# A change to a kernel

A Trainium2 kernel in Tile. Each change is traced through the code before it is run; then its result is given, and at the end why.

## The inputs

From the reference program:

~~~python
kernel_name = 'mk_metaformer_d2_conv_nchw128_e9d46f'
~~~

The reference program's inputs, by name, type and shape:

~~~text
x: float32 [4, 128, 64, 64]
L0_conv_Wq: float32 [128, 128]
L0_conv_bq: float32 [128]
L0_conv_Wk: float32 [128, 128]
L0_conv_bk: float32 [128]
L0_conv_Wv: float32 [128, 128]
L0_conv_bv: float32 [128]
L0_conv_Wo: float32 [128, 128]
L0_conv_bo: float32 [128]
L0_conv_off_dw_w: float32 [32, 1, 7, 7]
L0_conv_off_dw_b: float32 [32]
L0_conv_ln_w: float32 [32]
L0_conv_ln_b: float32 [32]
L0_conv_off_pw_w: float32 [2, 32]
L0_conv_rpe_w: float32 [128, 1, 3, 3]
L0_conv_rpe_b: float32 [128]
L0_ffn_W: float32 [128, 128]
L0_ffn_V: float32 [128, 128]
L0_ffn_gamma: float32 [128]
L0_ffn_beta: float32 [128]
L1_conv_W_in: float32 [8, 128, 512]
L1_conv_conv_w: float32 [8, 256, 4]
L1_conv_conv_b: float32 [8, 256]
L1_conv_W_xproj: float32 [8, 256, 40]
L1_conv_W_dt: float32 [8, 8, 256]
L1_conv_b_dt: float32 [8, 256]
L1_conv_A_log: float32 [8, 256, 16]
L1_conv_D_skip: float32 [8, 256]
L1_conv_W_out: float32 [8, 256, 128]
L1_conv_rms_w: float32 [8, 128]
L1_ffn_gate_w: float32 [64, 128]
L1_ffn_gate_b: float32 [64]
L1_ffn_weight1: float32 [64, 129, 512]
L1_ffn_weight2: float32 [64, 513, 128]
~~~

## The kernel

This version passes the check below. Parts that the changes do not touch are left out, as marked.

~~~python
from contextlib import ExitStack
import concourse.bass as bass
import concourse.tile as tile
from concourse import mybir
from concourse._compat import with_exitstack
from concourse.masks import make_identity
F32 = mybir.dt.float32
AF = mybir.ActivationFunctionType
ALU = mybir.AluOpType
AX = mybir.AxisListType
EXP_LN = "natural_log_exp_and_others"
PSUM = bass.MemoryType.PSUM
DRAM = bass.MemoryType.DRAM
P = 128
B = 4
H = W = 64
L = H * W
G = 4
HD = P // G
K = 7
BLK = 512
ROWS = BLK // W
NBLK = L // BLK
TC = 16
KR, KC = ROWS + K - 1, TC + K - 1
NKEY = KR * KC
CH_ROWS = (5, 5, 4)
CHK = CH_ROWS[0] * KC
NPAD = len(CH_ROWS) * CHK
DEPTH = 8
NH = 2
DI = NH * P
# ... lines 33 to 42 stand in the diff
RT = 128
V_BQ, V_BK, V_BV, V_BO, V_DWB, V_LNW, V_LNB, V_RPEB, V_GAMMA, V_BETA, V_GATEB, V_N = range(12)
class Ops:
    def __init__(self, nc, const):
        self.nc = nc
        self.ident = const.tile([P, P], F32, name="ident")
        make_identity(nc, self.ident)
        self.avg = const.tile([P, P], F32, name="avg")
        nc.vector.memset(self.avg, 1.0 / P)
        self.one = const.tile([P, 1], F32, name="one")
        nc.vector.memset(self.one, 1.0)
        self.eps5 = const.tile([P, 1], F32, name="eps5")
        nc.vector.memset(self.eps5, 1e-5)
        self.eps6 = const.tile([P, 1], F32, name="eps6")
        nc.vector.memset(self.eps6, 1e-6)
    def rstd(self, out, var, eps):
        self.nc.scalar.activation(out, var, AF.Ln, bias=eps)
        self.nc.scalar.activation(out, out, AF.Exp, scale=-0.5)
    def norm(self, out, x, n, avg, eps, work, psum, tag="mm"):
        nc = self.nc
        mean = psum.tile([P, n], F32, tag=tag, name="mean")
        nc.tensor.matmul(mean, avg, x, start=True, stop=True)
        xm = work.tile([P, n], F32, tag="xm", name="xm")
        nc.vector.tensor_tensor(xm, x, mean, ALU.subtract)
        sq = work.tile([P, n], F32, tag="sq", name="sq")
        nc.gpsimd.tensor_tensor(sq, xm, xm, ALU.mult)
        var = psum.tile([P, n], F32, tag=tag, name="var")
        nc.tensor.matmul(var, avg, sq, start=True, stop=True)
        r = work.tile([P, n], F32, tag="rstd", name="rstd")
        self.rstd(r, var, eps)
        shape = list(out.shape)
        if len(shape) == 3:
            xm = xm.rearrange("p (a b) -> p a b", a=shape[1])
            r = r.rearrange("p (a b) -> p a b", a=shape[1])
        nc.gpsimd.tensor_tensor(out, xm, r, ALU.mult)
def rows(ap, a=ROWS):
    return ap.rearrange("p (a b) -> p a b", a=a)
def conv_layer(tc, ops, I, x1_d, wx_d, stats):
    nc = tc.nc
    with ExitStack() as ctx:
        c = ctx.enter_context(tc.tile_pool(name="l0c", bufs=1))
        big = ctx.enter_context(tc.tile_pool(name="l0big", bufs=1))
        w = ctx.enter_context(tc.tile_pool(name="l0w", bufs=2))
        ps = ctx.enter_context(tc.tile_pool(name="l0ps", bufs=3, space=PSUM))
        ps_l = ctx.enter_context(tc.tile_pool(name="l0psl", bufs=2, space=PSUM))
        ps_t = ctx.enter_context(tc.tile_pool(name="l0pst", bufs=2, space=PSUM))
        ps_a = ctx.enter_context(tc.tile_pool(name="l0psa", bufs=1, space=PSUM))
        vec = c.tile([P, V_N], F32, name="vec")
        nc.sync.dma_start(out=vec, in_=I["vec"])
        proj = c.tile([P, 5, P], F32, name="proj")
        nc.sync.dma_start(out=proj, in_=I["proj"])
        wq, wk, wv, wo, wf = (proj[:, i, :] for i in range(5))
        dww = c.tile([P, K * K], F32, name="dww")
        nc.sync.dma_start(out=dww, in_=I["dw"])
        rpe = c.tile([P, 9], F32, name="rpe")
        nc.sync.dma_start(out=rpe, in_=I["rpe"])
        offw = c.tile([P, 2, P], F32, name="offw")
        nc.sync.dma_start(out=offw, in_=I["offw"])
        mask = c.tile([P, 9, NKEY], F32, name="mask")
        nc.sync.dma_start(out=mask, in_=I["mask"])
# ... lines 103 to 109 left out
        for t in range(9):
            nc.vector.tensor_scalar(rwo[:, t, :], wo, rpe[:, t : t + 1], None, ALU.mult)
# ... lines 112 to 115 left out
        scale = HD**-0.5
        for b in range(B):
# ... lines 118 to 120 left out
            qp = big.tile([P, H + 6, W + 6], F32, tag="qp", name="qp", bufs=2)
# ... lines 122 to 128 left out
            for i in range(NBLK):
                r = i * ROWS
                xb = w.tile([P, BLK], F32, tag="xb", name="xb")
                nc.sync.dma_start(out=xb, in_=I["x"][:, b, i * BLK : (i + 1) * BLK])
                ops.norm(xn[:, r : r + ROWS, 0:W], xb, BLK, ops.avg, ops.eps6, w, ps)
                pq = ps.tile([P, BLK], F32, tag="mm", name="pq")
                nc.tensor.matmul(rows(pq), wq, xn[:, r : r + ROWS, 0:W], start=True, stop=True)
                nc.scalar.activation(
                    qp[:, r + 3 : r + 3 + ROWS, 3 : W + 3], rows(pq), AF.Identity, bias=col(V_BQ)
                )
                nc.vector.tensor_scalar(
# ... lines 140 to 143 left out
                    ALU.add,
                )
            for i in range(NBLK):
                r = i * ROWS
                acc = w.tile([P, BLK], F32, tag="acc", name="acc")
                nc.vector.tensor_scalar(
                    rows(acc), qp[:, r : r + ROWS, 0:W], dww[:, 0:1], col(V_DWB), ALU.mult, ALU.add
                )
                for t in range(1, K * K):
                    dy, dx = divmod(t, K)
                    nc.vector.scalar_tensor_tensor(
# ... lines 155 to 158 left out
                        ALU.mult,
                        ALU.add,
                    )
                on = w.tile([P, BLK], F32, tag="on", name="on")
                ops.norm(on, acc, BLK, gavg, ops.eps6, w, ps)
                nc.scalar.activation(on, on, AF.Gelu, bias=col(V_LNB), scale=col(V_LNW))
                frac = []
                for ax in range(2):
                    po = ps.tile([P, BLK], F32, tag="mm", name="po")
                    nc.tensor.matmul(po, offw[:, ax, :], on, start=True, stop=True)
                    f = w.tile([P, BLK], F32, tag=f"frac{ax}", name="f")
                    nc.scalar.activation(f, po, AF.Tanh)
                    nc.gpsimd.tensor_scalar(f, f, 0.5, 0.5, ALU.mult, ALU.add)
# ... lines 172 to 174 left out
                for dy, eng in ((0, nc.gpsimd), (1, nc.vector)):
# ... lines 176 to 178 left out
                    eng.tensor_tensor(rows(t), right, left, ALU.subtract)
                    eng.tensor_tensor(rows(t), rows(t), fx, ALU.mult)
                    eng.tensor_tensor(rows(t), rows(t), left, ALU.add)
# ... lines 182 to 192 left out
            for i in range(NBLK):
# ... lines 194 to 196 left out
                for j in range(W // TC):
# ... lines 198 to 211 left out
                    last = CH_ROWS[2] * KC
# ... lines 213 to 216 left out
                    for g in range(G):
# ... lines 218 to 226 left out
                        lg = w.tile([P, NKEY], F32, tag="lg", name="lg")
                        nc.vector.tensor_tensor(lg, pl, mask[:, m, :], ALU.add)
                        nc.vector.tensor_reduce(
                            top[:, g : g + 1], lg, AX.X, ALU.max, negate=True
                        )
                        nc.gpsimd.tensor_scalar(
                            top[:, g : g + 1], top[:, g : g + 1], scale, None, ALU.mult
# ... lines 234 to 236 left out
                        nc.scalar.activation(
                            ex[:, 0:NKEY],
                            lg,
                            AF.Exp,
                            bias=top[:, g : g + 1],
                            scale=scale,
                            accum_out=tot[:, g : g + 1],
                        )
                        pt = ps_t.tile([P, 3, P], F32, tag="tr", name="pt")
                        for n in range(3):
                            nc.tensor.transpose(
                                pt[:CHK, n, :], ex[:, n * CHK : (n + 1) * CHK], ops.ident
                            )
                        at = w.tile([P, 3, P], F32, tag="at", name="at")
                        nc.scalar.copy(at[:CHK], pt[:CHK])
                        for n, nr in enumerate(CH_ROWS):
                            nc.tensor.matmul(
                                pa[:, ch],
                                at[: nr * KC, n, :],
# ... lines 256 to 261 left out
                    nc.vector.tensor_tensor(
                        att.rearrange("p (g d) -> p g d", g=G),
                        pa.rearrange("p (g d) -> p g d", g=G),
                        tot.unsqueeze(2).to_broadcast([P, G, HD]),
                        ALU.mult,
                    )
                    pt = ps_t.tile([P, 3, P], F32, tag="tr", name="pt")
                    nc.tensor.transpose(pt[:, 0, :], att, ops.ident)
                    nc.vector.tensor_scalar(
                        sblk[:, :, j * TC : (j + 1) * TC],
                        pt[:, 0, :].rearrange("p (a b) -> p a b", a=ROWS),
                        col(V_RPEB),
                        None,
                        ALU.add,
                    )
                po = ps.tile([P, BLK], F32, tag="mm", name="po")
                nc.tensor.matmul(
                    po, wo, sblk.rearrange("p a b -> p (a b)"), start=True, stop=False
                )
                for t in range(9):
                    dy, dx = divmod(t, 3)
                    nc.tensor.matmul(
                        rows(po),
# ... lines 285 to 289 left out
                here = (slice(None), b, slice(i * BLK, (i + 1) * BLK))
                xr = w.tile([P, BLK], F32, tag="xb", name="xr")
                nc.sync.dma_start(out=xr, in_=I["x"][here])
                x1 = w.tile([P, BLK], F32, tag="x1", name="x1")
                nc.vector.scalar_tensor_tensor(x1, po, col(V_BO), xr, ALU.add, ALU.add)
                nc.sync.dma_start(out=x1_d[here], in_=x1)
                tn = w.tile([P, BLK], F32, tag="on", name="tn")
                ops.norm(tn, x1, BLK, ops.avg, ops.eps5, w, ps)
                pw = ps.tile([P, BLK], F32, tag="mm", name="pw")
                nc.tensor.matmul(pw, wf, tn, start=True, stop=True)
                wx = w.tile([P, BLK], F32, tag="wx", name="wx")
                nc.scalar.copy(wx, pw)
                nc.vector.bn_stats(stats[:, b * NBLK + i, :], wx)
                nc.sync.dma_start(out=wx_d[here], in_=wx)
def recurrence(tc, ops, I, stats, wx_d, x1_d, x2_d):
    nc = tc.nc
    with ExitStack() as ctx:
        c = ctx.enter_context(tc.tile_pool(name="rc", bufs=1))
        w = ctx.enter_context(tc.tile_pool(name="rw", bufs=3))
        ps = ctx.enter_context(tc.tile_pool(name="rps", bufs=2, space=PSUM))
        vt = c.tile([P, P], F32, name="vt")
        nc.sync.dma_start(out=vt, in_=I["V"])
        vec = c.tile([P, V_N], F32, name="vec")
        nc.sync.dma_start(out=vec, in_=I["vec"])
        mv = c.tile([P, 2], F32, name="mv")
        nc.vector.bn_aggr(mv, stats.rearrange("p n s -> p (n s)"))
        sc = c.tile([P, 1], F32, name="sc")
        ops.rstd(sc, mv[:, 1:2], ops.eps5)
        nc.vector.tensor_tensor(sc, sc, vec[:, V_GAMMA : V_GAMMA + 1], ALU.mult)
        sh = c.tile([P, 1], F32, name="sh")
        nc.vector.tensor_tensor(sh, mv[:, 0:1], sc, ALU.mult)
        nc.vector.tensor_tensor(sh, vec[:, V_BETA : V_BETA + 1], sh, ALU.subtract)
        y0 = c.tile([P, B], F32, name="y0")
        nc.vector.memset(y0, 0.0)
        before = y0
        for n in range(L // RT):
            here = (slice(None), slice(None), slice(n * RT, (n + 1) * RT))
            wx = w.tile([P, B, RT], F32, tag="wx", name="wx")
            nc.sync.dma_start(out=wx, in_=wx_d[here])
            x1 = w.tile([P, B, RT], F32, tag="x1", name="x1")
            nc.sync.dma_start(out=x1, in_=x1_d[here])
            nc.vector.tensor_scalar(wx, wx, sc, sh, ALU.mult, ALU.add)
            p = ps.tile([P, RT, B], F32, tag="p", name="p")
            nc.tensor.matmul(
                p, ops.ident, wx.rearrange("p b t -> p t b"), start=True, stop=False,
                skip_group_check=True,
            )
            y = w.tile([P, RT, B], F32, tag="y", name="y")
            for t in range(RT):
                nc.tensor.matmul(
                    p[:, t, :], vt, before, start=False, stop=True, skip_group_check=True
                )
                nc.scalar.activation(y[:, t, :], p[:, t, :], AF.Sigmoid)
                before = y[:, t, :]
            nc.gpsimd.tensor_tensor(x1, x1, y.rearrange("p t b -> p b t"), ALU.add)
            nc.sync.dma_start(out=x2_d[here], in_=x1)
W_CONV, W_D, W_MADE = 0, DC * DI, DC * DI + NH * P
W_Z, W_X, W_DT, W_OUT, W_GIVEN = 0, DI, DI + NH * P, 2 * DI + NH * P, 2 * DI + 2 * NH * P
def mamba_weights(tc, ops, I, made_d):
    nc = tc.nc
    with tc.tile_pool(name="mw", bufs=2) as w:
        skip = w.tile([P, DEPTH, NH], F32, name="skip", bufs=1)
        nc.sync.dma_start(out=skip, in_=I["m_skip"])
        for l in range(DEPTH):
            wi = w.tile([P, DI], F32, tag="wi", name="wi")
            nc.sync.dma_start(out=wi, in_=I["m_in"][l])
            taps = w.tile([P, DC, DI], F32, tag="taps", name="taps")
            nc.sync.dma_start(out=taps, in_=I["m_taps"][l].partition_broadcast(P))
            made = w.tile([P, W_MADE], F32, tag="made", name="made")
            for t in range(DC):
                nc.gpsimd.tensor_tensor(
                    made[:, W_CONV + t * DI : W_CONV + (t + 1) * DI], wi, taps[:, t, :], ALU.mult
                )
            for h in range(NH):
                nc.vector.tensor_scalar(
                    made[:, W_D + h * P : W_D + (h + 1) * P],
                    ops.ident,
                    skip[:, l, h : h + 1],
                    None,
# ... lines 369 to 386 stand in the diff
        nc.sync.dma_start(out=bdt, in_=I["m_bdt"])
        rmsw = c.tile([P, DEPTH], F32, name="rmsw")
        nc.sync.dma_start(out=rmsw, in_=I["m_rms"])
        A = c.tile([P, DEPTH, NH, NS], F32, name="A")
# ... lines 391 to 557 stand in the diff
    with ExitStack() as ctx:
        c = ctx.enter_context(tc.tile_pool(name="ec", bufs=1))
        big = ctx.enter_context(tc.tile_pool(name="eb", bufs=1))
        w = ctx.enter_context(tc.tile_pool(name="ew", bufs=2))
        wt = ctx.enter_context(tc.tile_pool(name="ewt", bufs=4))
        ps = ctx.enter_context(tc.tile_pool(name="eps", bufs=4, space=PSUM))
        ps_t = ctx.enter_context(tc.tile_pool(name="epst", bufs=2, space=PSUM))
        gate = c.tile([P, 2, P], F32, name="gate")
        nc.sync.dma_start(out=gate, in_=I["gate"])
        vec = c.tile([P, V_N], F32, name="vec")
        nc.sync.dma_start(out=vec, in_=I["vec"])
        b1 = c.tile([P, NHC, E], F32, name="b1")
        nc.sync.dma_start(out=b1, in_=I["b1"])
        b2 = c.tile([P, E], F32, name="b2")
        nc.sync.dma_start(out=b2, in_=I["b2"])
        pooled = c.tile([P, E, B], F32, name="pooled")
        picks = [big.tile([P, L], F32, name=f"pick{i}") for i in range(B // 2)]
        for pr in range(B // 2):
            lg = big.tile([P, L], F32, tag="lg", name="lg")
            tok = [big.tile([P, NT, P], F32, tag=f"tok{i}", name="tok") for i in range(2)]
            for i in range(NBLK):
                pg = ps.tile([P, BLK], F32, tag="pg", name="pg", bufs=2)
                for k in range(2):
                    x3 = w.tile([P, BLK], F32, tag="x3", name="x3")
                    nc.sync.dma_start(
                        out=x3, in_=x3_d[:, 2 * pr + k, i * BLK : (i + 1) * BLK]
                    )
                    t = w.tile([P, BLK], F32, tag="t", name="t")
                    ops.norm(t, x3, BLK, ops.avg, ops.eps5, w, ps, tag="mm")
                    nc.tensor.matmul(pg, gate[:, k, :], t, start=k == 0, stop=k == 1)
                    pt = ps_t.tile([P, 4, P], F32, tag="pt", name="pt")
                    for n in range(4):
                        nc.tensor.transpose(pt[:, n, :], t[:, n * P : (n + 1) * P], ops.ident)
                    nc.scalar.copy(tok[k][:, 4 * i : 4 * i + 4, :], pt)
                nc.vector.tensor_scalar(
                    lg[:, i * BLK : (i + 1) * BLK], pg, vec[:, V_GATEB : V_GATEB + 1], None, ALU.add
                )
            top = w.tile([P, 8], F32, tag="top", name="top")
            nc.vector.max(out=top, in_=lg)
            neg = w.tile([P, 1], F32, tag="neg", name="neg")
            nc.vector.tensor_scalar(neg, top[:, 0:1], -1.0, None, ALU.mult)
            tot = w.tile([P, 1], F32, tag="tot", name="tot")
            nc.scalar.activation(lg, lg, AF.Exp, bias=neg, accum_out=tot)
            nc.vector.reciprocal(tot, tot)
            nc.vector.tensor_scalar(lg, lg, tot, None, ALU.mult)
            best = w.tile([P, 8], F32, tag="best", name="best")
            nc.vector.max(out=best, in_=lg)
            rest = big.tile([P, L], F32, tag="rest", name="rest")
            nc.vector.match_replace(out=rest, in_to_replace=best, in_values=lg, imm_value=0.0)
            nc.gpsimd.tensor_tensor(picks[pr], lg, rest, ALU.subtract)
            pk = big.tile([P, NT, P], F32, tag="pk", name="pk")
            for q in range(NT // 4):
                pt = ps_t.tile([P, 4, P], F32, tag="pt", name="pt")
                for n in range(4):
                    o = (4 * q + n) * P
                    nc.tensor.transpose(pt[:, n, :], picks[pr][:, o : o + P], ops.ident)
                nc.scalar.copy(pk[:, 4 * q : 4 * q + 4, :], pt)
            for k in range(2):
                pp = ps.tile([P, E], F32, tag="mm", name="pp")
# ... lines 617 to 622 left out
        ohT = c.tile([P, B, E], F32, name="ohT")
        NE = 16
        for q in range(E // NE):
            ph = ps.tile([P, NE, NHC, B], F32, tag="mm", name="ph")
            for n in range(NE):
                e = q * NE + n
                w1 = wt.tile([P, HID], F32, tag="w1", name="w1")
                nc.sync.dma_start(out=w1, in_=I["w1"][e, 0:P, :])
                for k in range(NHC):
                    nc.tensor.matmul(
                        ph[:, n, k, :], w1[:, k * P : (k + 1) * P], pooled[:, e, :],
                        start=True, stop=True,
                    )
            hid = w.tile([P, NE, NHC, B], F32, tag="hid", name="hid")
            for k in range(NHC):
                nc.vector.tensor_tensor(
                    hid[:, :, k, :],
                    ph[:, :, k, :],
                    b1[:, k, q * NE : (q + 1) * NE].unsqueeze(2).to_broadcast([P, NE, B]),
                    ALU.add,
                )
            nc.scalar.activation(hid, hid, AF.Gelu)
            po = ps.tile([P, NE, B], F32, tag="mm", name="po")
            for n in range(NE):
                e = q * NE + n
                w2 = wt.tile([P, NHC, P], F32, tag="w2", name="w2")
                nc.sync.dma_start(
                    out=w2, in_=I["w2"][e, 0:HID, :].rearrange("(k p) o -> p k o", p=P)
                )
                for k in range(NHC):
                    nc.tensor.matmul(
                        po[:, n, :], w2[:, k, :], hid[:, n, k, :],
                        start=k == 0, stop=k == NHC - 1,
                    )
            for b in range(B):
                nc.vector.tensor_tensor(
                    ohT[:, b, q * NE : (q + 1) * NE], po[:, :, b], b2[:, q * NE : (q + 1) * NE],
                    ALU.add,
                )
        for pr in range(B // 2):
            pt = ps_t.tile([P, 4, P], F32, tag="pt", name="pt")
            nc.tensor.transpose(
                pt[:, 0, :], ohT[:, 2 * pr : 2 * pr + 2, :].rearrange("p b e -> p (b e)"), ops.ident
            )
            for k in range(2):
                b = 2 * pr + k
                oh = w.tile([P, P], F32, tag="oh", name="oh")
                nc.vector.memset(oh, 0.0)
                nc.vector.tensor_copy(oh[k * E : (k + 1) * E, :], pt[k * E : (k + 1) * E, 0, :])
                for i in range(NBLK):
                    here = (slice(None), b, slice(i * BLK, (i + 1) * BLK))
                    po = ps.tile([P, BLK], F32, tag="mm", name="po")
                    nc.tensor.matmul(
                        po, oh, picks[pr][:, i * BLK : (i + 1) * BLK], start=True, stop=True
                    )
                    x3 = w.tile([P, BLK], F32, tag="x3", name="x3")
                    nc.sync.dma_start(out=x3, in_=x3_d[here])
                    nc.vector.tensor_tensor(x3, x3, po, ALU.add)
                    nc.sync.dma_start(out=out[here], in_=x3)
@with_exitstack
def tile_kernel(ctx: ExitStack, tc: tile.TileContext, I, out):
    nc = tc.nc
    const = ctx.enter_context(tc.tile_pool(name="const", bufs=1))
    dram = ctx.enter_context(tc.tile_pool(name="scratch", bufs=1, space=DRAM))
    nc.scalar.preload_act_table_set(EXP_LN)
    ops = Ops(nc, const)
    stats = const.tile([P, B * NBLK, 6], F32, name="stats")
    x1_d = dram.tile([P, B, L], F32, name="x1_d")
    x2_d = dram.tile([P, B, L], F32, name="x2_d")
    x3_d = dram.tile([P, B, L], F32, name="x3_d")
    wx_d = dram.tile([P, B, L], F32, name="wx_d")
    made_d = dram.tile([DEPTH, P, W_MADE], F32, name="made_d")
# ... lines 695 to 701 stand in the diff
    def seen(first, count, window, size):
        start = min(max(first - K // 2, 0), size - window)
        q = np.arange(first, first + count)
        k = np.arange(start, start + window)
        lo = np.clip(q - K // 2, 0, size - K)[:, None]
        return (k[None] >= lo) & (k[None] < lo + K)
    r = [seen(f, ROWS, KR, H) for f in (0, ROWS, H - ROWS)]
    c = [seen(f, TC, KC, W) for f in (0, TC, W - TC)]
    m = np.stack([np.einsum("ak,bl->abkl", x, y).reshape(P, NKEY) for x in r for y in c], axis=1)
    return np.where(m, np.float32(0), np.float32(-1e30)).astype(np.float32)
def layouts(a):
    import numpy as np
    def halves(v):
        return np.moveaxis(v.reshape(DEPTH, NH, P, *v.shape[2:]), 2, 0)
    f = {k: np.asarray(v) for k, v in a.items()}
    o = {}
    o["x"] = f["x"].reshape(B, P, L).transpose(1, 0, 2)
    o["proj"] = np.stack(
        [f[n].T for n in ("L0_conv_Wq", "L0_conv_Wk", "L0_conv_Wv", "L0_conv_Wo", "L0_ffn_W")],
        axis=1,
    )
    o["V"] = f["L0_ffn_V"].T
    vec = [f[f"L0_conv_b{n}"] for n in "qkvo"]
    vec += [np.tile(f[f"L0_conv_{n}"], G) for n in ("off_dw_b", "ln_w", "ln_b")]
    vec += [f["L0_conv_rpe_b"], f["L0_ffn_gamma"], f["L0_ffn_beta"], np.tile(f["L1_ffn_gate_b"], 2)]
    o["vec"] = np.stack(vec, axis=1)
    o["dw"] = np.tile(f["L0_conv_off_dw_w"].reshape(HD, K * K), (G, 1))
    o["rpe"] = f["L0_conv_rpe_w"].reshape(P, 9)
    offw = np.zeros((P, 2, P), np.float32)
    for g in range(G):
        ch = slice(g * HD, (g + 1) * HD)
# ... lines 733 to 736 left out
    o["m_in"] = w_in[:, :, :DI]
    o["m_taps"] = f["L1_conv_conv_w"].transpose(0, 2, 1)
    given = np.zeros((DEPTH, P, W_GIVEN), np.float32)
    given[:, :, W_Z : W_Z + DI] = w_in[:, :, DI:]
    for h in range(NH):
        ch = slice(h * P, (h + 1) * P)
        given[:, :, W_X + h * P : W_X + h * P + RK + 2 * NS] = f["L1_conv_W_xproj"][:, ch]
        given[:, :, W_OUT + h * P : W_OUT + (h + 1) * P] = f["L1_conv_W_out"][:, ch]
    given[:, :RK, W_DT : W_DT + DI] = f["L1_conv_W_dt"]
    o["m_given"] = given
# ... lines 747 to 751 left out
    gate = np.zeros((P, 2, P), np.float32)
    gate[:, 0, :E] = f["L1_ffn_gate_w"].T
    gate[:, 1, E:] = f["L1_ffn_gate_w"].T
    o["gate"] = gate
    o["w1"] = f["L1_ffn_weight1"]
# ... lines 757 to 760 left out
def kernel(**inputs):
# ... lines 762 to 764 left out
    arrays, I = {}, {}
    for name, a in layouts(inputs).items():
        arrays[f"in_{name}_dram"] = a
        I[name] = nc.dram_tensor(f"in_{name}_dram", a.shape, F32, kind="ExternalInput").ap()
    out = nc.dram_tensor("out_dram", (P, B, L), F32, kind="ExternalOutput").ap()
    with tile.TileContext(nc) as tc:
        tile_kernel(tc, I, out)
    r = run_bass_kernel_spmd(nc, [arrays], core_ids=[0])
    return r.results[0]["out_dram"].transpose(1, 0, 2).reshape(B, P, H, W)
~~~

## The check

Each version is built for the chip and then run in the instruction-level simulator with its race detector on. The run must end, and the outputs must be finite and agree with the reference within bounds. A version can fail by a data race, a semaphore race, a deadlock, NaN or inf, wrong values, a read of memory that it has not written, or a refusal by the build. The simulator fills memory that was never written with NaN and refuses most reads of bytes that still belong to an earlier tile. Tile gives a tile its slot at its first write; tiles of one tag take their slots in the order in which the code first writes them, while other ready work may be reordered; a deadlock over slots is found when the kernel is built.

## Change 1, to the kernel above

~~~diff
--- before.py
+++ after.py
@@ -33,10 +33,8 @@
 NS = 16
 RK = 8
 DC = 4
-TL = 256
+TL = 512
 NCK = L // TL
-SG = 8
-NSG = NS // SG
 E = 64
 HID = 512
 NHC = HID // P
@@ -369,18 +367,28 @@
                     ALU.mult,
                 )
             nc.sync.dma_start(out=made_d[l], in_=made)
+class Body:
+    def __init__(self, ck, l, b):
+        self.ck, self.l, self.b = ck, l, b
+        self.Cb = {}
 def mamba(tc, ops, I, made_d, x2_d, x3_d):
     nc = tc.nc
+    NSLOT = NS // 2 * NH
+    NB = TL // P
+    HQ = TL // 2
     with ExitStack() as ctx:
         c = ctx.enter_context(tc.tile_pool(name="mc", bufs=1))
         wp = ctx.enter_context(tc.tile_pool(name="mwp", bufs=2))
+        w1 = ctx.enter_context(tc.tile_pool(name="mw1", bufs=1))
         w = ctx.enter_context(tc.tile_pool(name="mwk", bufs=2))
-        bc = ctx.enter_context(tc.tile_pool(name="mbc", bufs=2))
-        sc = ctx.enter_context(tc.tile_pool(name="msc", bufs=3))
-        up = ctx.enter_context(tc.tile_pool(name="mu", bufs=7))
+        dap = ctx.enter_context(tc.tile_pool(name="mda", bufs=4))
+        hsp = ctx.enter_context(tc.tile_pool(name="mhs", bufs=5))
+        cbp = ctx.enter_context(tc.tile_pool(name="mcb", bufs=8))
+        up = ctx.enter_context(tc.tile_pool(name="mu", bufs=6))
         dr = ctx.enter_context(tc.tile_pool(name="mdr", bufs=4, space=DRAM))
-        ps = ctx.enter_context(tc.tile_pool(name="mps", bufs=1, space=PSUM))
-        ps2 = ctx.enter_context(tc.tile_pool(name="mps2", bufs=2, space=PSUM))
+        psf = ctx.enter_context(tc.tile_pool(name="mpf", bufs=2, space=PSUM))
+        psx = ctx.enter_context(tc.tile_pool(name="mpx", bufs=2, space=PSUM))
+        psy = ctx.enter_context(tc.tile_pool(name="mpy", bufs=1, space=PSUM))
         cb = c.tile([P, DEPTH, NH], F32, name="cb")
         nc.sync.dma_start(out=cb, in_=I["m_cb"])
         bdt = c.tile([P, DEPTH, NH], F32, name="bdt")
@@ -391,167 +399,356 @@
         nc.sync.dma_start(out=A, in_=I["m_A"])
         nc.scalar.activation(A, A, AF.Exp)
         nc.vector.tensor_scalar(A, A, -1.0, None, ALU.mult)
+        i64 = c.tile([P, 64], F32, name="i64")
+        nc.vector.tensor_tensor(i64, ops.ident[:, 0:64], ops.ident[:, 64:P], ALU.add)
         tail = c.tile([P, DEPTH, B, DC - 1], F32, name="tail")
         nc.vector.memset(tail, 0.0)
         state = c.tile([P, DEPTH, B, NH, NS], F32, name="state")
         nc.vector.memset(state, 0.0)
-        decays = [c.tile([P, SG, TL + 1], F32, name=f"decay{i}") for i in range(3)]
-        for d in decays:
-            nc.vector.memset(d[:, :, 0:1], 0.0)
-        n_dec = 0
         T0 = DC - 1
         us = {}
         weights = {}
-        def start(ck, b):
-            x2 = w.tile([P, TL], F32, tag="x2", name="x2")
-            nc.sync.dma_start(out=x2, in_=x2_d[:, b, ck * TL : (ck + 1) * TL])
-            us[b] = up.tile([P, T0 + TL], F32, tag="u", name="u")
-            ops.norm(us[b][:, T0:], x2, TL, ops.avg, ops.eps6, w, ps2, tag="o")
+        def bank():
+            return psf.tile([P, TL], F32, tag="f", name="f")
+        def blocks(ap):
+            return ap.rearrange("p (q b t) -> p b q t", q=2, b=NB)
         def load(l):
             made = wp.tile([P, W_MADE], F32, tag="made", name="made")
             nc.sync.dma_start(out=made, in_=made_d[l])
             given = wp.tile([P, W_GIVEN], F32, tag="given", name="given")
             nc.sync.dma_start(out=given, in_=I["m_given"][l])
             weights[l] = made, given
-        def front(l, b):
-            made, given = weights[l]
-            u = us[b]
-            nc.gpsimd.tensor_copy(u[:, 0:T0], tail[:, l, b, :])
-            nc.gpsimd.tensor_copy(tail[:, l, b, :], u[:, TL : TL + T0])
-            px = ps.tile([P, NH, TL], F32, tag="px", name="px")
-            pz = ps.tile([P, NH, TL], F32, tag="pz", name="pz")
-            xc = w.tile([P, NH, TL], F32, tag="xc", name="xc")
+        def start_a(o):
+            o.x2 = w1.tile([P, TL], F32, tag="x2", name="x2")
+            nc.sync.dma_start(out=o.x2, in_=x2_d[:, o.b, o.ck * TL : (o.ck + 1) * TL])
+        def start_b(o):
+            mean = bank()
+            nc.tensor.matmul(mean, ops.avg, o.x2, start=True, stop=True)
+            o.xm = w1.tile([P, TL], F32, tag="xm", name="xm")
+            nc.vector.tensor_tensor(o.xm, o.x2, mean, ALU.subtract)
+        def start_c(o):
+            sq = w1.tile([P, TL], F32, tag="sq", name="sq")
+            nc.scalar.activation(sq, o.xm, AF.Square)
+            o.var = bank()
+            nc.tensor.matmul(o.var, ops.avg, sq, start=True, stop=True)
+            rstd(o.var, ops.eps6)
+        def start_d(o):
+            us[o.b] = up.tile([P, T0 + TL], F32, tag="u", name="u")
+            nc.vector.tensor_tensor(us[o.b][:, T0:], o.xm, o.var, ALU.mult)
+        def rstd(v, eps):
+            r = w1.tile([P, TL], F32, tag="r", name="r")
+            nc.scalar.activation(r, v, AF.Ln, bias=eps)
+            nc.scalar.activation(v, r, AF.Exp, scale=-0.5)
+        def halo(o):
+            o.made, o.given = weights[o.l]
+            o.u = us[o.b]
+            nc.gpsimd.tensor_copy(o.u[:, 0:T0], tail[:, o.l, o.b, :])
+            nc.gpsimd.tensor_copy(tail[:, o.l, o.b, :], o.u[:, TL : TL + T0])
+            o.px = {}
+        def proj(o, h, t):
+            if t == 0:
+                o.px[h] = bank()
+            at = W_CONV + t * DI + h * P
+            nc.tensor.matmul(
+                o.px[h], o.made[:, at : at + P], o.u[:, t : t + TL], start=t == 0, stop=t == DC - 1
+            )
+        def silu(o):
+            o.xc = w.tile([P, NH, TL], F32, tag="xc", name="xc")
+            o.gate = w.tile([P, NH, TL], F32, tag="gate", name="gate", bufs=3)
             for h in range(NH):
-                for t in range(DC):
-                    o = W_CONV + t * DI + h * P
-                    nc.tensor.matmul(
-                        px[:, h, :], made[:, o : o + P], u[:, t : t + TL],
-                        start=t == 0, stop=t == DC - 1,
-                    )
+                nc.scalar.activation(
+                    o.xc[:, h, :], o.px[h], AF.Silu, bias=cb[:, o.l, h : h + 1]
+                )
             for h in range(NH):
-                o = W_Z + h * P
+                pz = bank()
+                at = W_Z + h * P
+                nc.tensor.matmul(pz, o.given[:, at : at + P], o.u[:, T0:], start=True, stop=True)
+                nc.scalar.activation(o.gate[:, h, :], pz, AF.Silu)
+            nc.scalar.preload_act_table_set(EXP_LN)
+        def xproj(o):
+            pd = bank()
+            for h in range(NH):
+                at = W_X + h * P
                 nc.tensor.matmul(
-                    pz[:, h, :], given[:, o : o + P], u[:, T0:], start=True, stop=True
-                )
+                    pd, o.given[:, at : at + P], o.xc[:, h, :], start=h == 0, stop=h == NH - 1
+                )
+            o.dbl = w1.tile([P, NB, 2, 64], F32, tag="dbl", name="dbl")
+            nc.scalar.copy(o.dbl, blocks(pd))
+            o.c_d = dr.tile([NS, TL], F32, tag="c_d", name="c_d")
+            for q in range(2):
+                nc.sync.dma_start(
+                    out=o.c_d[:, q * HQ : (q + 1) * HQ].rearrange("s (n t) -> s n t", n=NB),
+                    in_=o.dbl[RK + NS : RK + 2 * NS, :, q, :],
+                )
+        def give_c(o, sp):
+            o.Cb[sp] = cbp.tile([P, 2, TL], F32, tag="Cb", name="Cb")
+            nc.sync.dma_start(
+                out=o.Cb[sp], in_=o.c_d[2 * sp : 2 * sp + 2].partition_broadcast(P)
+            )
+        def step_proj(o):
+            o.pt = {}
             for h in range(NH):
-                nc.scalar.activation(xc[:, h, :], px[:, h, :], AF.Silu, bias=cb[:, l, h : h + 1])
-            gate = w.tile([P, NH, TL], F32, tag="gate", name="gate")
-            silu = nc.scalar.activation(gate, pz, AF.Silu)
-            with tc.issue_after(silu.ins):
-                nc.scalar.preload_act_table_set(EXP_LN)
-            pd = ps.tile([P, TL], F32, tag="pd", name="pd")
+                o.pt[h] = bank()
+                at = W_DT + h * P
+                nc.tensor.matmul(
+                    blocks(o.pt[h]), o.given[:, at : at + P], o.dbl, start=True, stop=True
+                )
+        def softplus(o):
+            o.dt = w.tile([P, NH, TL], F32, tag="dt", name="dt")
+            e = w1.tile([P, NH, TL], F32, tag="yTs", name="e")
+            lg = w1.tile([P, NH, TL], F32, tag="dtx", name="lg")
             for h in range(NH):
-                o = W_X + h * P
-                nc.tensor.matmul(
-                    pd, given[:, o : o + P], xc[:, h, :], start=h == 0, stop=h == NH - 1
-                )
-            dbl = w.tile([P, TL], F32, tag="dbl", name="dbl")
-            nc.vector.tensor_copy(dbl, pd)
-            bc_d = dr.tile([2, NS, TL], F32, tag="bc_d", name="bc_d")
-            nc.sync.dma_start(out=bc_d.rearrange("a s t -> (a s) t"), in_=dbl[RK : RK + 2 * NS, :])
-            Bb = bc.tile([P, NS, TL], F32, tag="Bb", name="Bb")
-            nc.sync.dma_start(out=Bb, in_=bc_d[0].partition_broadcast(P))
-            Cb = bc.tile([P, NS, TL], F32, tag="Cb", name="Cb")
-            nc.sync.dma_start(out=Cb, in_=bc_d[1].partition_broadcast(P))
-            pt = ps.tile([P, NH, TL], F32, tag="pt", name="pt")
-            e = w.tile([P, NH, TL], F32, tag="e", name="e")
-            dt = w.tile([P, NH, TL], F32, tag="dt", name="dt")
-            for h in range(NH):
-                o = W_DT + h * P
-                nc.tensor.matmul(pt[:, h, :], given[:, o : o + P], dbl, start=True, stop=True)
-            for h in range(NH):
-                nc.scalar.activation(e[:, h, :], pt[:, h, :], AF.Abs, bias=bdt[:, l, h : h + 1])
+                nc.scalar.activation(e[:, h, :], o.pt[h], AF.Abs, bias=bdt[:, o.l, h : h + 1])
                 nc.vector.tensor_scalar(
-                    dt[:, h, :], pt[:, h, :], bdt[:, l, h : h + 1], 0.0, ALU.add, ALU.max
+                    o.dt[:, h, :], o.pt[h], bdt[:, o.l, h : h + 1], 0.0, ALU.add, ALU.max
                 )
             nc.scalar.activation(e, e, AF.Exp, scale=-1.0)
-            lg = w.tile([P, NH, TL], F32, tag="lg", name="lg")
             nc.scalar.activation(lg, e, AF.Ln, bias=ops.one)
-            nc.gpsimd.tensor_tensor(dt, dt, lg, ALU.add)
+            nc.gpsimd.tensor_tensor(o.dt, o.dt, lg, ALU.add)
             nc.vector.tensor_scalar(lg, e, 1.0, 1.0, ALU.add, ALU.subtract)
             nc.gpsimd.tensor_tensor(e, e, lg, ALU.subtract)
-            nc.gpsimd.tensor_tensor(dt, dt, e, ALU.add)
-            dtx = w.tile([P, NH, TL], F32, tag="dtx", name="dtx")
-            nc.vector.tensor_tensor(dtx, dt, xc, ALU.mult)
-            return made, given, xc, gate, Bb, Cb, dt, dtx
-        def back(l, b, made, given, xc, gate, Bb, Cb, dt, dtx):
-            nonlocal n_dec
-            y = w.tile([P, NH, TL], F32, tag="y", name="y")
+            nc.gpsimd.tensor_tensor(o.dt, o.dt, e, ALU.add)
+        def step_x(o):
+            o.dtx = w1.tile([P, NH, TL], F32, tag="dtx", name="dtx")
             for h in range(NH):
-                py = ps2.tile([P, TL], F32, tag="py", name="py")
+                to = o.dtx[:, h, :].rearrange("p (n q t) -> p n q t", n=NB, q=2)
+                nc.gpsimd.tensor_tensor(
+                    to, blocks(o.dt[:, h, :]), blocks(o.xc[:, h, :]), ALU.mult
+                )
+        def turn(o, h):
+            if h == 0:
+                o.dtxT = w.tile([P, NH, NB, P], F32, tag="dtxT", name="dtxT")
+            p = bank()
+            for n in range(NB):
+                nc.tensor.transpose(
+                    p[:, n * P : (n + 1) * P],
+                    o.dtx[:, h, n * P : (n + 1) * P],
+                    ops.ident,
+                )
+            nc.scalar.copy(o.dtxT[:, h].rearrange("p n d -> p (n d)"), p)
+        def turn_b(o):
+            o.BT = bank()
+            for n in range(NB):
+                nc.tensor.transpose(
+                    o.BT[:, n * P : (n + 1) * P],
+                    o.dbl[:, n].rearrange("p q t -> p (q t)"),
+                    ops.ident,
+                )
+        def diag(o, n):
+            if n == 0:
+                o.diag = w.tile([P, NB, NS // 2, 64, 2], F32, tag="diag", name="diag")
+            for k in range(2):
+                at = n * P + RK + k
+                nc.vector.tensor_tensor(
+                    o.diag[:, n, :, :, k],
+                    o.BT[:, at : at + NS : 2].unsqueeze(2).to_broadcast([P, NS // 2, 64]),
+                    i64.unsqueeze(1).to_broadcast([P, NS // 2, 64]),
+                    ALU.mult,
+                )
+        def decay(o, j):
+            sp, h = divmod(j, NH)
+            if j == 0:
+                o.dA = {}
+            o.dA[j] = dap.tile([P, 2, TL], F32, tag="dA", name="dA")
+            for k in range(2):
+                s = 2 * sp + k
+                nc.scalar.activation(
+                    o.dA[j][:, k, :], o.dt[:, h, :], AF.Exp, scale=A[:, o.l, h, s : s + 1]
+                )
+        def inputs(o, j):
+            sp, h = divmod(j, NH)
+            if j == 0:
+                o.dBx = {}
+            o.dBx[j] = psx.tile([P, TL, 2], F32, tag="dBx", name="dBx")
+            for n in range(NB):
+                for q in range(2):
+                    at = q * HQ + n * 64
+                    row = slice(q * 64, (q + 1) * 64)
+                    nc.tensor.matmul(
+                        o.dBx[j][:, at : at + 64, :],
+                        o.dtxT[row, h, n, :],
+                        o.diag[row, n, sp],
+                        start=True,
+                        stop=True,
+                    )
+        def scan(o, j):
+            sp, h = divmod(j, NH)
+            if j == 0:
+                o.hs = {}
+            hs = o.hs[j] = hsp.tile([P, 2, TL], F32, tag="hs", name="hs")
+            for k in range(2):
+                s = 2 * sp + k
+                nc.vector.tensor_tensor_scan(
+                    hs[:, k, :],
+                    o.dA[j][:, k, :],
+                    o.dBx[j][:, :, k],
+                    state[:, o.l, o.b, h, s : s + 1],
+                    ALU.mult,
+                    ALU.add,
+                )
+        def times_c(o, j):
+            sp, h = divmod(j, NH)
+            hs = o.hs[j]
+            nc.gpsimd.tensor_copy(
+                state[:, o.l, o.b, h, 2 * sp : 2 * sp + 2].unsqueeze(2), hs[:, :, TL - 1 : TL]
+            )
+            nc.gpsimd.tensor_tensor(hs, hs, o.Cb[sp], ALU.mult)
+        def skips(o):
+            o.yT = psy.tile([P, NH, NB, P], F32, tag="yT", name="yT")
+            for h in range(NH):
+                at = W_D + h * P
+                for n in range(NB):
+                    nc.tensor.matmul(
+                        o.yT[:, h, n, :],
+                        o.xc[:, h, n * P : (n + 1) * P],
+                        o.made[:, at : at + P],
+                        start=n == 0,
+                        stop=True,
+                        skip_group_check=True,
+                    )
+        def add_up(o, j):
+            h = j % NH
+            for k in range(2):
+                for n in range(NB):
+                    nc.tensor.matmul(
+                        o.yT[:, h, n, :],
+                        o.hs[j][:, k, n * P : (n + 1) * P],
+                        ops.ident,
+                        start=False,
+                        stop=True,
+                        is_transpose=True,
+                        skip_group_check=True,
+                    )
+        def leave(o):
+            o.yTs = w1.tile([P, NH, TL], F32, tag="yTs", name="yTs")
+            for h in range(NH):
+                nc.scalar.copy(o.yTs[:, h, :], o.yT[:, h].rearrange("p n d -> p (n d)"))
+            o.y = w1.tile([P, NH, TL], F32, tag="y", name="y")
+        def turn_back(o, h):
+            p = bank()
+            for n in range(NB):
+                nc.tensor.transpose(p[:, n * P : (n + 1) * P], o.yTs[:, h, n * P : (n + 1) * P], ops.ident)
+            nc.vector.tensor_tensor(o.y[:, h, :], p, o.gate[:, h, :], ALU.mult)
+        def out_proj(o):
+            po = bank()
+            for h in range(NH):
+                at = W_OUT + h * P
                 nc.tensor.matmul(
-                    py, made[:, W_D + h * P : W_D + (h + 1) * P], xc[:, h, :],
-                    start=True, stop=False,
-                )
-                for sg in range(NSG):
-                    ss = slice(sg * SG, (sg + 1) * SG)
-                    dA = decays[n_dec % len(decays)]
-                    n_dec += 1
-                    for s in range(SG):
-                        n = sg * SG + s
-                        nc.scalar.activation(
-                            dA[:, s, 1:], dt[:, h, :], AF.Exp, scale=A[:, l, h, n : n + 1]
-                        )
-                    hs = sc.tile([P, SG, TL + 1], F32, tag="hs", name="hs")
-                    nc.vector.tensor_copy(hs[:, :, 0:1], state[:, l, b, h, ss].unsqueeze(2))
-                    nc.vector.tensor_tensor(
-                        hs[:, :, 1:],
-                        dtx[:, h : h + 1, :].to_broadcast([P, SG, TL]),
-                        Bb[:, ss, :],
-                        ALU.mult,
-                    )
-                    flat = hs.rearrange("p s t -> p (s t)")
-                    nc.vector.tensor_tensor_scan(
-                        flat, dA.rearrange("p s t -> p (s t)"), flat, 0.0, ALU.mult, ALU.add
-                    )
-                    nc.vector.tensor_copy(
-                        state[:, l, b, h, ss].unsqueeze(2), hs[:, :, TL : TL + 1]
-                    )
-                    nc.gpsimd.tensor_tensor(hs[:, :, 1:], hs[:, :, 1:], Cb[:, ss, :], ALU.mult)
-                    for s in range(SG):
-                        nc.tensor.matmul(
-                            py, ops.ident, hs[:, s, 1:], start=False,
-                            stop=sg == NSG - 1 and s == SG - 1,
-                        )
-                nc.vector.tensor_tensor(y[:, h, :], py, gate[:, h, :], ALU.mult)
-            po = ps2.tile([P, TL], F32, tag="o", name="po")
-            for h in range(NH):
-                o = W_OUT + h * P
-                nc.tensor.matmul(
-                    po, given[:, o : o + P], y[:, h, :], start=h == 0, stop=h == NH - 1
-                )
-            sq = w.tile([P, TL], F32, tag="sq", name="sq")
-            nc.scalar.activation(sq, po, AF.Square)
-            pm = ps2.tile([P, TL], F32, tag="o", name="pm")
-            nc.tensor.matmul(pm, ops.avg, sq, start=True, stop=True)
-            r = w.tile([P, TL], F32, tag="rstd", name="r")
-            ops.rstd(r, pm, ops.eps5)
-            us[b] = up.tile([P, T0 + TL], F32, tag="u", name="u")
-            nc.vector.scalar_tensor_tensor(
-                us[b][:, T0:], po, rmsw[:, l : l + 1], r, ALU.mult, ALU.mult
-            )
-        def end(ck, b):
-            here = (slice(None), b, slice(ck * TL, (ck + 1) * TL))
-            x3 = w.tile([P, TL], F32, tag="x3", name="x3")
+                    po, o.given[:, at : at + P], o.y[:, h, :], start=h == 0, stop=h == NH - 1
+                )
+            o.sq = w1.tile([P, TL], F32, tag="sq", name="sq")
+            nc.scalar.activation(o.sq, po, AF.Square)
+            o.pos = w1.tile([P, TL], F32, tag="pos", name="pos")
+            nc.scalar.activation(o.pos, po, AF.Copy, scale=rmsw[:, o.l : o.l + 1])
+        def rms(o):
+            o.pm = bank()
+            nc.tensor.matmul(o.pm, ops.avg, o.sq, start=True, stop=True)
+            rstd(o.pm, ops.eps5)
+        def rms_u(o):
+            us[o.b] = up.tile([P, T0 + TL], F32, tag="u", name="u")
+            nc.vector.tensor_tensor(us[o.b][:, T0:], o.pos, o.pm, ALU.mult)
+        def end(o):
+            here = (slice(None), o.b, slice(o.ck * TL, (o.ck + 1) * TL))
+            x3 = w1.tile([P, TL], F32, tag="x3", name="x3")
             nc.sync.dma_start(out=x3, in_=x2_d[here])
-            nc.gpsimd.tensor_tensor(x3, x3, us[b][:, T0:], ALU.add)
+            nc.gpsimd.tensor_tensor(x3, x3, us[o.b][:, T0:], ALU.add)
             nc.sync.dma_start(out=x3_d[here], in_=x3)
-        bodies = [(ck, l, b) for ck in range(NCK) for l in range(DEPTH) for b in range(B)]
-        before = None
-        for body in [*bodies, None]:
-            if body is not None:
-                ck, l, b = body
-                if b == 0:
-                    load(l)
-                if l == 0:
-                    start(ck, b)
-                ahead = front(l, b)
-            if before is not None:
-                (ck, l, b), made = before
-                back(l, b, *made)
-                if l == DEPTH - 1:
-                    end(ck, b)
-            before = body, ahead
+        bodies = [Body(ck, l, b) for ck in range(NCK) for l in range(DEPTH) for b in range(B)]
+        def get(i):
+            return bodies[i] if 0 <= i < len(bodies) else None
+        def front(n, j):
+            if j == 0:
+                halo(n)
+            if j in (0, 1):
+                proj(n, 0, 2 * j)
+                proj(n, 0, 2 * j + 1)
+            elif j in (3, 4):
+                proj(n, 1, 2 * (j - 3))
+                proj(n, 1, 2 * (j - 3) + 1)
+            elif j == 5:
+                silu(n)
+            elif j == 6:
+                xproj(n)
+            elif j == 8:
+                step_proj(n)
+            elif j == 9:
+                softplus(n)
+            elif j == 10:
+                turn_b(n)
+                step_x(n)
+            elif j == 12:
+                turn(n, 0)
+            elif j == 13:
+                turn(n, 1)
+            if 11 <= j <= 12:
+                diag(n, 2 * (j - 11))
+                diag(n, 2 * (j - 11) + 1)
+            if 8 <= j:
+                give_c(n, j - 8)
+        def last(q, j):
+            if j == 1:
+                leave(q)
+            elif j == 2:
+                turn_back(q, 0)
+            elif j == 6:
+                turn_back(q, 1)
+            elif j == 7:
+                out_proj(q)
+            elif j == 10:
+                rms(q)
+            elif j == 11:
+                rms_u(q)
+            elif j == 12 and q.l == DEPTH - 1:
+                end(q)
+        def begin(s, j):
+            if j == 8:
+                start_a(s)
+            elif j == 13:
+                start_b(s)
+            elif j == 14:
+                start_c(s)
+            elif j == 15:
+                start_d(s)
+        load(0)
+        for s in bodies[0:2]:
+            for j in range(NSLOT):
+                begin(s, j)
+        for j in range(NSLOT):
+            front(bodies[0], j)
+        decay(bodies[0], 0)
+        decay(bodies[0], 1)
+        inputs(bodies[0], 0)
+        for i in range(len(bodies) + 1):
+            o, n, q, s = get(i), get(i + 1), get(i - 1), get(i + 2)
+            if o is not None and o.b == 1 and i + 3 < len(bodies):
+                load((o.l + 1) % DEPTH)
+            for j in range(NSLOT):
+                if o is not None:
+                    if j + 2 < NSLOT:
+                        decay(o, j + 2)
+                    elif n is not None:
+                        decay(n, j + 2 - NSLOT)
+                    if j + 1 < NSLOT:
+                        inputs(o, j + 1)
+                    elif n is not None:
+                        inputs(n, 0)
+                    scan(o, j)
+                    times_c(o, j)
+                    if j == 2:
+                        skips(o)
+                    elif j == 3:
+                        add_up(o, 0)
+                        add_up(o, 1)
+                    elif j > 3:
+                        add_up(o, j - 2)
+                if q is not None and j < 2:
+                    add_up(q, NSLOT - 2 + j)
+                if q is not None:
+                    last(q, j)
+                if n is not None:
+                    front(n, j)
+                if s is not None and s.l == 0:
+                    begin(s, j)
 def experts(tc, ops, I, x3_d, out):
     nc = tc.nc
     NT = L // P
@@ -695,7 +892,8 @@
     mamba_weights(tc, ops, I, made_d)
     conv_layer(tc, ops, I, x1_d, wx_d, stats)
     recurrence(tc, ops, I, stats, wx_d, x1_d, x2_d)
-    mamba(tc, ops, I, made_d, x2_d, x3_d)
+    with tc.manual_schedule():
+        mamba(tc, ops, I, made_d, x2_d, x3_d)
     experts(tc, ops, I, x3_d, out)
 def attention_masks():
     import numpy as np
~~~

### Trace

**Step 1, hunks.** (a) `TL` 256→512, so `NCK`=8; `SG`, `NSG` go. (b) Class `Body` added; SBUF pools `mw1` (1), `mda` (4), `mhs` (5), `mcb` (8), `mu` (6); PSUM pools `mpf` (2), `mpx` (2), `mpy` (1). (c) `i64` added, `decays` removed. (d) `start`/`front`/`back` split into small stages; B goes through `dtxT`, `BT`, `diag` and a PE product into `dBx`; C through `c_d`, `Cb`; the state sum through `is_transpose` matmuls into `yT`. (e) A driver with `NSLOT`=16 slots per body. (f) `tc.manual_schedule()` around `mamba`.

**Step 2, PSUM space.** `f`: 512 fp32, one bank, ×2. `dBx`: 1024 fp32, two banks, ×2. `yT`: 2·4·128 = 1024 fp32, two banks, ×1. The sum is 2+4+2 = 8, exactly full.

**Step 3, SBUF in bytes per partition.** `mw1`: x2, xm, sq, r, dbl, pos, x3 at 2048, and yTs, dtx, y at 4096 = 26624. `mwp`: 2·(5120+4096) = 18432. `mwk`: xc 8192, gate 12288, dt 8192, dtxT 8192, diag 32768 = 69632. `mda` 16384, `mhs` 20480, `mcb` 32768, `mu` about 12400, `mc` about 5920, const about 1900. The total is near 204500 against roughly 212992 usable, so about 8 KiB remains.

**Step 4, do the block layouts agree?** `blocks` maps time q·256+b·64+t to [b,q,t]; `dbl` holds that order. The `c_d` store writes columns q·256+n·64+t from `dbl[24:40, n, q, t]`, which are the C rows (RK+NS=24). `step_proj` writes through `blocks(o.pt[h])`, giving natural time in `pt`. `step_x` writes `dtx` as (n q t), so `turn` block n has partitions (q,t). `turn_b` gives `BT` the same partitions; `BT[:, n*P+8+k : +16 : 2]` has 8 states 2sp+k. `i64[p,t']` is one at p mod 64 = t'. Hence `inputs` yields dtx·B at time q·256+n·64+t', the order that `scan` reads at `[:, :, k]`. The indices agree.

**Step 5, row tiles.** `row = slice(q*64, ...)` gives K=64 matmuls on different row tiles, alternating. The Trainium skill's PSUM page says different row tiles must not write one bank × quadrant together. Do they? q=0 writes elements 2·n·64, so 0..511: the tile's first bank. q=1 starts at 512: the second bank. With n=3, q=1: at=448, elements 896..1023. Each row tile keeps its own bank, on both slots, and other matmuls write other tiles' banks. This one is clear.

**Step 6, written bits.** In `skips`, `start=n == 0` clears bank h, and n=1..3 find clear bits and overwrite. `add_up` follows with `start=False`, adding onto set bits. Does a transpose add? The PSUM page restricts "never accumulates" to 1- and 2-byte elements and says an fp32 transpose sets bits; all operands are fp32. That supports accumulation, though the skill does not state an fp32 transpose add outright. Shape: `hs[:,k,block]` transposed gives [t, channel], matching `xc.T @ diag(D)` in `yT`. `px` groups own their banks; `dBx` has only single-shot writes.

**Step 7, `f` slots in issue order.** j=0: px0 takes A, held. j=2: `turn_back(q,0)` takes B and its vector read frees it. j=3: px1 takes B. j=5: `silu` reads both, then two pz pass through. j=6: turn_back, then pd. j=7: po. j=8: pt0, pt1, freed at j=9. j=10: pm, then BT; j=11 `rms_u` frees pm; j=12 `turn(n,0)` takes that slot while `diag` still reads BT after it; the turn's own copy needs no BT. j=13: turn(n,1), mean. j=14: var, freed at j=15. Never more than two are live. px1 needs whichever slot is free, not a fixed rotation, and slots come from a free pool. No cycle appears.

**Step 8, other rings.** dBx: `inputs(o,j+1)` comes before `scan(o,j)`, two live of 2. dA: j, j+1, j+2, three of 4. hs: at j=3 tiles 0..3 are live, four of 5; at j=0,1 q's 14 and 15 are consumed. yT: `add_up(q,15)` then `leave(q)` at j=1, new `skips(o)` at j=2. Cb: at j=15 `times_c(o,15)` issues before `give_c(n,7)`; eight suffice. gate: bodies i-1, i, i+1 live at j=5, three of 3. xc: last read by `skips(o)` at j=2, next tile written at j=5. dt: `decay(o,15)` at j=13, two live. diag, dtxT: last read by `inputs(o,15)` at j=14, two live. Shared tags: yTs is read at j=2,6, e is written at j=9; lg is done before dtx at j=10; sq is read at j=10, rewritten at j=14.

**Step 9, order of data.** Is `us[b]` replaced too early? For body (ck+1,0,0), `start_d` runs where o=(ck,7,2), j=15; `end` for b=0 ran where o=(ck,7,1), j=12. `rms_u` of body m runs at iteration m+1, `halo` of m+4 at iteration m+3. Bodies 0 and 1 come from the prologue, 2 and 3 from iterations 0 and 1. At most about four u tiles live of 6.
Weights: the load at o.b=1 replaces layer l-1, whose `out_proj` ended at o.b=0. The last load serves layer 7; `i + 3 < len(bodies)` stops at the end.
State: `times_c` copies column 511 before the in-place product by C, and the next chunk's scan reads it 32 bodies later. Tail: u[:, 512:515] are the last three of 515 columns.

**Step 10, legality.** GpSimd touches SBUF only in `halo`, `softplus`, `step_x`, `times_c`, `end`. Vector instructions have at most one PSUM tensor each (`diag`, `scan`, `softplus`, `turn_back`, `rms_u`, `start_b`, `start_d`). `scan` reads two banks at stride 2; the advanced page allows several banks per instruction. Its initial value is a [P,1] SBUF operand. `rstd` writes fp32 into PSUM from ScalarE, legal. `AF.Copy` with a [P,1] scale is new; the Trainium skill says an ACTIVATE takes pointer scales and says nothing against Copy. `preload_act_table_set(EXP_LN)` loses `issue_after`, but the manual order keeps it after both Silu calls. Whether the builder has further rules in `manual_schedule` cannot be seen here.

**Step 11, tail of the loop.** i=128: o, n, s are None; q=bodies[127] gets `add_up` 14 and 15, then `last` through `end`. Nothing is dropped.

**Step 12, weighing.** No fault was found. The riskiest new access is `add_up`'s accumulating fp32 transpose, supported by `start=n == 0` in `skips` and the PSUM page limiting non-accumulation to narrow elements. Next are the alternating row tiles, closed by `at = q * HQ + n * 64`. The forecast is a pass, with some doubt over the transpose add and the Copy scale.

Verdict before the run: it passes the check (chance of passing: 79 in 100).

### Result

The version passed the check. It also gave the right result on a Trainium2 chip.

## Why change 1 passed

A near version deadlocked:

~~~text
DeadlockException: Deadlock detected!
Tile gate_24851 (needed by I-24856, InstActivation from kernel.py::466) is waiting for a slot of tag 'gate' (without tag= or offset=, a tile's tag is its name) of pool 'mwk' (bufs=2); all of that tag's slots are held by gate_24069, gate_24320.
Tile f_24886 (needed by I-24887, InstMatmult from kernel.py::629) is waiting for a slot of tag 'f' (without tag= or offset=, a tile's tag is its name) of pool 'mpf' (bufs=2); all of that tag's slots are held by f_24854, f_24857.
If the tiles on a line above must be live at the same time, raise bufs= for their tag or give some of them another tag.
  line 967, in kernel: with tile.TileContext(nc) as tc:
~~~

From that version to this one:

~~~diff
--- before.py
+++ after.py
@@ -384,5 +384,5 @@
         dap = ctx.enter_context(tc.tile_pool(name="mda", bufs=4))
         hsp = ctx.enter_context(tc.tile_pool(name="mhs", bufs=5))
-        cbp = ctx.enter_context(tc.tile_pool(name="mcb", bufs=9))
+        cbp = ctx.enter_context(tc.tile_pool(name="mcb", bufs=8))
         up = ctx.enter_context(tc.tile_pool(name="mu", bufs=6))
         dr = ctx.enter_context(tc.tile_pool(name="mdr", bufs=4, space=DRAM))
@@ -455,5 +455,5 @@
         def silu(o):
             o.xc = w.tile([P, NH, TL], F32, tag="xc", name="xc")
-            o.gate = w.tile([P, NH, TL], F32, tag="gate", name="gate")
+            o.gate = w.tile([P, NH, TL], F32, tag="gate", name="gate", bufs=3)
             for h in range(NH):
                 nc.scalar.activation(
@@ -476,8 +476,9 @@
             nc.scalar.copy(o.dbl, blocks(pd))
             o.c_d = dr.tile([NS, TL], F32, tag="c_d", name="c_d")
-            nc.sync.dma_start(
-                out=o.c_d.rearrange("s (q n t) -> s n q t", n=NB, q=2),
-                in_=o.dbl[RK + NS : RK + 2 * NS],
-            )
+            for q in range(2):
+                nc.sync.dma_start(
+                    out=o.c_d[:, q * HQ : (q + 1) * HQ].rearrange("s (n t) -> s n t", n=NB),
+                    in_=o.dbl[RK + NS : RK + 2 * NS, :, q, :],
+                )
         def give_c(o, sp):
             o.Cb[sp] = cbp.tile([P, 2, TL], F32, tag="Cb", name="Cb")
~~~

The tightest place is the life of `gate`. In iteration i, `silu(n)` at j == 5 first writes the tile of body i+1. The tile of body i-1 is still needed, because `turn_back(q, 1)` reads `o.gate[:, h, :]` at j == 6, and body i's tile is wholly unread. Three tiles are therefore live, and `tag="gate", name="gate", bufs=3` gives each a slot.

The near version left the tag at the pool's `bufs=2`. Its message says `gate_24851`, needed by an InstActivation, waits while `gate_24069` and `gate_24320` hold both slots. Those are likely the tiles of bodies i-1 and i. The reader that would free the older one comes after the blocked Silu in the written order, and that read needs a bank from `bank()`.

The second line of the message has `f_24886` waiting behind `f_24854` and `f_24857`. They are likely the two `pz` banks, whose readers are the Silu activations into the blocked gate tile, and the waiting matmul is likely the transpose in `turn_back(q, 1)`. So Silu waits for a gate slot, the gate slot for `turn_back`, and `turn_back` for a bank that Silu must free. A third slot breaks the cycle. The message reports the two waits and the slots' holders; the links that close the cycle are read from the code.

The trace in hindsight. The forecast was right. Step 8 decided it: "gate: bodies i-1, i, i+1 live at j=5, three of 3" is the exact count that the near version lacked by one. Step 7's count of at most two live `f` banks also holds, given that `gate` does not block.

Step 11 is false in its numbers. `bodies` has `NCK * DEPTH * B` = 8·8·4 = 256 entries, so the last pass of the loop is i=256 with q=bodies[255], not i=128 with bodies[127]. Its conclusion stands, because the loop runs to `len(bodies) + 1` and that pass still finishes the last body.

The result, on simulator and chip, settles the doubts about the accumulating fp32 transpose, the `AF.Copy` with a pointer scale and the builder's handling of `manual_schedule`. Step 10 left that last point open as a guess. Step 12 ranked the transpose first, although the near version shows the gate slots to be a place with no margin.

To carry over. When a software pipeline under a fixed issue order spreads a tile's write and last read over several bodies, count the tiles of that tag live at the slot where the new one is first written, before the older one's last read, and compare with `bufs`; then see whether that last read needs a PSUM bank held by the blocked writer.
